# A change to a kernel

A Trainium2 kernel in raw Bass. Each change is traced through the code before it is run; then its result is given, and at the end why.

## The inputs

From the reference program:

~~~python
kernel_name = 'mk_perceiver_d1_seqx_r4_e59c96'
~~~

The reference program's inputs, by name, type and shape:

~~~text
x: float32 [2, 256, 256]
ctx_1024: float32 [2, 4096, 256]
itok_BxS_0_255: int32 [2, 256]
L0_xattn_Wqkv: float32 [4, 768, 256]
L0_xattn_bqkv: float32 [4, 768]
L0_xattn_Wo: float32 [4, 256, 256]
L0_xattn_bo: float32 [4, 256]
L0_xattn_Wq_c: float32 [4, 256, 256]
L0_xattn_Wkv_c: float32 [4, 512, 256]
L0_xattn_Wo_c: float32 [4, 256, 256]
L0_xattn_Wg: float32 [4, 1024, 256]
L0_xattn_Wu: float32 [4, 1024, 256]
L0_xattn_Wd: float32 [4, 256, 1024]
L0_xattn_n1: float32 [4, 256]
L0_xattn_n2: float32 [4, 256]
L0_xattn_n3: float32 [4, 256]
L0_xattn_nf: float32 [256]
L0_attn_wq: float32 [256, 256]
L0_attn_wkv: float32 [512, 256]
L0_attn_wo: float32 [256, 256]
L0_attn_gamma: float32 [256]
L0_attn_beta: float32 [256]
L0_ffn_w_gate: float32 [1024, 256]
L0_ffn_w_up: float32 [1024, 256]
L0_ffn_w_down: float32 [256, 1024]
~~~

## The kernel

This version passes the check below. Parts that the changes do not touch are left out, as marked.

~~~python
from contextlib import ExitStack
# ... lines 2 to 7 stand in the diff
ACT = mybir.ActivationFunctionType
AX_X = mybir.AxisListType.X
P = 128
B, L, D = 2, 256, 256
H, HD = 16, 16
NL = 4
S_CTX = 4096
LOOKBACK = 128
F = 1024
QT = L // P
KT = D // P
HT = H // KT
FT = F // P
# ... lines 21 to 26 left out
WA_QKV, WA_O, WA_N = 0, KT * 3 * D, KT * 4 * D
WB_Q, WB_KV, WB_O, WB_N = 0, KT * D, KT * 3 * D, KT * 4 * D
WC_G, WC_U, WC_D, WC_N = 0, KT * F, 2 * KT * F, 2 * KT * F + FT * D
# ... lines 30 to 33 left out
NSELF, NCROSS = len(SELF), len(CROSS)
GROUPS = [(0, b, *g) for b in range(B) for g in SELF] + [(1, b, *g) for b in range(B) for g in CROSS]
NG = len(GROUPS)
S0, S1, C0, C1 = 0, NSELF, B * NSELF, B * NSELF + NCROSS
WINDOW = [(blk, k, half) for blk in range(QT) for k in range(KT) for half in range(2)] + [("corner", 0, 0)]
NORMS = 3 * B
SBANKS, PBANKS, DBANKS = 3, 2, 2
LAYER_USES = (
    [u for b in range(B) for u in (f"n0{b}", f"qk{b}0", f"qk{b}1", f"v{b}", f"tq{b}0", f"tq{b}1")]
    + [u for b in range(B) for u in (f"oT{b}", f"wo{b}", f"n1{b}", f"kv{b}", f"qc{b}0", f"qc{b}1")]
    + [u for b in range(B) for u in (f"coT{b}", f"cwo{b}", f"n2{b}")]
# ... lines 45 to 47 left out
    + ["moT0", "mwo0", "fn0", "moT1", "mwo1", "fn1", "gT0", "d0"] + [u for t in range(1, 4) for u in (f"gT{t}", f"d{t}")]
)
# ... lines 50 to 55 stand in the diff
    seen, at = [0] * DBANKS, {}
    for n, u in enumerate(uses):
        at[u] = (n % DBANKS, seen[n % DBANKS])
        seen[n % DBANKS] += 1
    return at, seen
LAYER_AT, LAYER_TOTAL = bank_order(LAYER_USES)
TAIL_AT, _ = bank_order(TAIL_USES)
def perceiver(nc, x_in, ctx_in, seg_in, wa_in, wb_in, wc_in, nrm_in, bias_in, vec_in, wt_in, wf_in, const_in, out):
    stack = ExitStack()
    with stack:
        def sb(name, shape, dt=F32):
            return stack.enter_context(nc.sbuf_tensor(name, shape, dt))
        def ps(name):
            return stack.enter_context(nc.psum_tensor(name, [P, 512], F32))
        def sem(name):
            return stack.enter_context(nc.semaphore(name))
        X0 = sb("X0", [P, 4, D])
        X = sb("X", [P, 4, D])
        hs = sb("hs", [P, 4, D])
        hT = [sb(f"hT{b}", [P, KT, L]) for b in range(B)]
        WAB = sb("WAB", [P, WA_N + WB_N])
        WA, WB = WAB[:, 0:WA_N], WAB[:, WA_N:WA_N + WB_N]
        WC = sb("WC", [P, WC_N])
# ... lines 79 to 85 stand in the diff
        HID = [sb(f"HID{b}", [P, 2 * QT * 2 * D]) for b in range(B)]
        QK = [HID[b][:, 0:QT * 2 * D].rearrange("p (t n) -> p t n", t=QT) for b in range(B)]
        QR = [HID[b][:, QT * 2 * D:].rearrange("p (t n) -> p t n", t=QT) for b in range(B)]
        AT = [HID[b][:, :].rearrange("p (f n) -> p f n", f=FT) for b in range(B)]
        V = [sb(f"V{b}", [P, QT, D]) for b in range(B)]
        QM = [sb(f"QM{b}", [P, KT, HT, L]) for b in range(B)]
        kTs = [sb(f"kTs{b}", [P, KT, L]) for b in range(B)]
# ... lines 93 to 97 left out
        oT = [sb(f"oT{b}", [P, KT, L]) for b in range(B)]
        CT = sb("CT", [P, KT, B, P])
        CTg = sb("CTg", [P, KT, P])
# ... lines 101 to 107 stand in the diff
        rstd = sb("rstd", [P, NORMS, QT])
        mhalf = sb("mhalf", [P, QT])
# ... lines 110 to 125 left out
        few = sb("few", [1, 8])
        cnt = sb("cnt", [1, NBLK - 1])
# ... lines 128 to 135 stand in the diff
        mv = sb("mv", [P, 8, QT, 2])
        lve = sb("lve", [P, 8, QT])
# ... lines 138 to 140 left out
        awsum = sb("awsum", [P, 3])
        negmagic = sb("negmagic", [P, 1])
# ... lines 143 to 152 stand in the diff
        psS = [ps(f"psS{i}") for i in range(SBANKS)]
        psP = [ps(f"psP{i}") for i in range(PBANKS)]
        psO = ps("psO")
        psD = [ps(f"psD{i}") for i in range(DBANKS)]
        QB = [psP, psS[0:2]]
        c_ld, x_ld, seg_ld, vec_ld = sem("c_ld"), sem("x_ld"), sem("seg_ld"), sem("vec_ld")
        wa_ld, wb_ld, wc_ld, nrm_ld, bias_ld = sem("wa_ld"), sem("wb_ld"), sem("wc_ld"), sem("nrm_ld"), sem("bias_ld")
        wt_ld, wf_ld, ct_ld, g_ct_ld = sem("wt_ld"), sem("wf_ld"), sem("ct_ld"), sem("g_ct_ld")
        d_full = [sem(f"d_full{i}") for i in range(DBANKS)]
        d_free = [sem(f"d_free{i}") for i in range(DBANKS)]
        consts_set = sem("consts_set")
        nb_set = sem("nb_set")
        few_done = sem("few_done")
        x_first = sem("x_first")
        ss_set, ms_set, rstd_set, h_set = (sem(n) for n in ("ss_set", "ms_set", "rstd_set", "h_set"))
        cos_set, sin_set, qr_set = (sem(n) for n in ("cos_set", "sin_set", "qr_set"))
        xbo_set = sem("xbo_set")
        s_full, s_max, s_exp, t_full, t_copied, pv_done = (
            sem(n) for n in ("s_full", "s_max", "s_exp", "t_full", "t_copied", "pv_done"))
# ... lines 172 to 177 stand in the diff
        g_s_full, g_bmax, g_max, g_exp, g_t_full, g_t_copied, g_pv_done = (
            sem(n) for n in ("g_s_full", "g_bmax", "g_max", "g_exp", "g_t_full", "g_t_copied", "g_pv_done"))
        g_dm, g_nmr, g_al, g_lr, g_scaled, g_added = (
            sem(n) for n in ("g_dm", "g_nmr", "g_al", "g_lr", "g_scaled", "g_added"))
        sg_set = sem("sg_set")
        ln_var, ln_rstd = sem("ln_var"), sem("ln_rstd")
        v_step = sem("v_step")
        an_set = sem("an_set")
        ws_full, sig_set, tau_set, wpv_done = sem("ws_full"), sem("sig_set"), sem("tau_set"), sem("wpv_done")
        mo_set = sem("mo_set")
        qg_full, qg_free, qu_full, qu_free = sem("qg_full"), sem("qg_free"), sem("qu_full"), sem("qu_free")
        gq_scale_set, gq_scaled, gq_clamped = sem("gq_scale_set"), sem("gq_scaled"), sem("gq_clamped")
        asum_set, mw_set, tern_set, sgu_set = sem("asum_set"), sem("mw_set"), sem("tern_set"), sem("sgu_set")
        pool_set, tern_step = sem("pool_set"), sem("tern_step")
        xq_set, gq_set = sem("xq_set"), sem("gq_set")
        stored = sem("stored")
# ... lines 194 to 203 left out
        Wkv = WB[:, WB_KV:WB_O].rearrange("p (k n) -> p k n", k=KT)
        Woc = WB[:, WB_O:WB_N].rearrange("p (k n) -> p k n", k=KT)
# ... lines 206 to 212 stand in the diff
        def free_for(l, use):
            k, n = (LAYER_AT if use in LAYER_AT else TAIL_AT)[use]
            return d_free[k], l * LAYER_TOTAL[k] + n + 1
        def emptied(l, use):
            k, n = (LAYER_AT if use in LAYER_AT else TAIL_AT)[use]
            return d_free[k], l * LAYER_TOTAL[k] + n + 2
# ... lines 219 to 238 left out
        def _(sp):
            sp.dma_start(X0[:, :, :], x_in).then_inc(x_ld, 16)
            sp.dma_start(const[:, :], const_in).then_inc(c_ld, 16)
            sp.dma_start(nrm[:, :], nrm_in[0]).then_inc(nrm_ld, 16)
            sp.dma_start(WA, wa_in[0]).then_inc(wa_ld, 16)
            sp.dma_start(bias[:, :], bias_in[0:1, :].broadcast_to([P, 4 * D])).then_inc(bias_ld, 16)
            sp.dma_start(rowI[:, :], seg_in[4 * P:8 * P].rearrange("(a n) -> a n", a=1)).then_inc(seg_ld, 16)
            sp.dma_start(segI[:, :], seg_in[0:4 * P].rearrange("(p t) -> p t", t=4)).then_inc(seg_ld, 16)
            sp.dma_start(CT[:, :, :, :], ctx_in[0]).then_inc(ct_ld, 16)
# ... lines 248 to 254 stand in the diff
            def further_blocks(l, b):
                with sp.If(nx > 0):
                    with sp.Fori(0, nx) as j:
                        sp.wait_ge(g_kv_full, (l * B + b) * nx + j + 1)
                        sp.dma_start(CTg[:, :, :], ctx_in[j + 1][:, :, b, :]).then_inc(g_ct_ld, 16)
            with sp.Fori(0, NL - 1) as l:
                sp.wait_ge(*emptied(l, "v1"))
                sp.wait_ge(xbo_set, (l + 1) * B)
                sp.dma_start(bias[:, :], bias_in[l + 1].rearrange("(a n) -> a n", a=1).broadcast_to([P, 4 * D])).then_inc(bias_ld, 16)
                sp.wait_ge(*filled(l, "wo1"))
                sp.dma_start(WA, wa_in[l + 1]).then_inc(wa_ld, 16)
                for b in range(B):
                    further_blocks(l, b)
                sp.wait_ge(*filled(l, "cwo1"))
                sp.dma_start(WB, wb_in[l + 1]).then_inc(wb_ld, 16)
                sp.wait_ge(*emptied(l, "n21"))
# ... lines 271 to 276 stand in the diff
                sp.wait_ge(*emptied(NL, f"d{t}"))
                sp.dma_start(out[t], X[:, t, :]).then_inc(stored, 16)
            sp.wait_ge(stored, 4 * 16)
        @block.tensor
        def _(pe):
            def transposes(l, use, src, b):
                pe.wait_ge(*free_for(l, use))
                for k in range(KT):
                    for t in range(QT):
                        mm = pe.transpose(bank(use)[:, k * L + t * P:k * L + (t + 1) * P],
# ... lines 287 to 295 left out
            def qkv(l, b, part):
                if part == 0:
                    pe.wait_ge(*emptied(l, f"n0{b}"))
# ... lines 299 to 329 left out
            def scores(l, i):
                cross, b, q, h0, nh, keys = GROUPS[i]
                if i in (S0, S1):
                    pe.wait_ge(*emptied(l, f"tq{b}0"))
                if i in (S0 + 2, S1 + 2):
                    pe.wait_ge(*emptied(l, f"tq{b}1"))
                if i in (C0, C1):
                    pe.wait_ge(mask_set, 1)
                    pe.wait_ge(*emptied(l, f"kv{b}"))
                    pe.wait_ge(*emptied(l, f"qc{b}0"))
                if i in (C0 + 2, C1 + 2):
                    pe.wait_ge(*emptied(l, f"qc{b}1"))
                if i >= SBANKS:
                    pe.wait_ge(s_exp, l * NG + i - SBANKS + 1)
# ... lines 344 to 353 left out
            def pv(l, i):
                cross, b, q, h0, nh, keys = GROUPS[i]
                first = i in (S0, S1, C0, C1)
                if i == S0:
                    pe.wait_ge(*emptied(l, "v0"))
                    pe.wait_ge(y_free, l * B + 1)
                if i == S1:
                    pe.wait_ge(*emptied(l, "v1"))
# ... lines 362 to 380 left out
            def out_proj(l, b, use, W, source):
                pe.wait_ge(*emptied(l, source))
# ... lines 383 to 386 left out
            def cross_q(l, b):
                pe.wait_ge(*emptied(l, f"n1{b}"))
                pe.wait_ge(wb_ld, l * 16 + 16)
                for m in range(KT):
                    use = f"qc{b}{m}"
                    pe.wait_ge(*free_for(l, use))
                    project(l, use, 0, lambda k: Wqc[:, k, m * P:(m + 1) * P],
                            lambda k: hT[b][:, k, :]).then_inc(full(use), 1)
# ... lines 395 to 408 left out
            def further_blocks(l, b, nx):
                with pe.If(nx > 0):
                    with pe.Fori(0, nx) as j:
                        c = pe.snap((l * B + b) * nx + j)
                        pe.wait_ge(g_ct_ld, c * 16 + 16)
                        pe.wait_ge(*emptied(l, KV_BANK[b]))
# ... lines 415 to 443 left out
                                mm.then_inc(g_pv_done, 1)
                        pe.wait_ge(g_added, c + 1)
# ... lines 446 to 462 stand in the diff
                    pe.wait_ge(y_free, l * B + 2)
                for t in range(QT):
                    for f in range(FT):
                        mm = pe.matmul(psO[:, t * D:(t + 1) * D], AT[b][:, f, t * P:(t + 1) * P], Wd[:, f, :],
                                       start=(f == 0), stop=(f == FT - 1))
                mm.then_inc(y_full, 1)
            def attention(l, nx):
                between = {
# ... lines 471 to 476 left out
                    C0 + 2: lambda: out_proj(l, 1, "wo1", Wo, "oT1"),
                    C0 + 4: lambda: norm_T(l, 1, 1), C0 + 5: lambda: cross_kv(l, 1), C0 + 6: lambda: cross_q(l, 1),
                    C1 + 2: lambda: out_T(l, 0, "coT0", On[0], con_set, l * B + 1),
# ... lines 480 to 511 left out
                rotated_T(0, 0, k)
            pe.wait_ge(nb_set, 1)
            nx = pe.value_load(NX[0:1, 0:1], min_val=0, max_val=NBLK - 1)
# ... lines 515 to 524 stand in the diff
                        qkv(l + 1, 0, 0)
                        qkv(l + 1, 0, 1)
# ... lines 527 to 530 left out
                down(l, 1)
            attention(NL - 1, nx)
            hidden_0(NL - 1)
            def window_T(b):
                pe.wait_ge(an_set, b + 1)
                transposes(NL, f"an{b}", hs[:, 2 * b:2 * b + 2, :], b)
            def window_q(b):
                pe.wait_ge(wt_ld, 16)
                pe.wait_ge(*emptied(NL, f"an{b}"))
                for m in range(KT):
                    pe.wait_ge(*free_for(NL, f"wq{m}{b}"))
                    project(NL, f"wq{m}{b}", 0, lambda k: Wt[:, 0, k, m * P:(m + 1) * P],
                            lambda k: hT[b][:, k, :]).then_inc(full(f"wq{m}{b}"), 1)
# ... lines 544 to 552 left out
            def window_scores(i):
                b, (blk, k, half) = i // NW, WINDOW[i % NW]
                if i % NW == 0:
                    pe.wait_ge(*emptied(NL, f"wk{b}"))
                    pe.wait_ge(*emptied(NL, f"wq0{b}"))
                if i % NW == 2:
                    pe.wait_ge(*emptied(NL, f"wq1{b}"))
                if i >= SBANKS:
                    pe.wait_ge(sig_set, i - SBANKS + 1)
                S = psS[i % SBANKS]
# ... lines 563 to 570 left out
            def window_pv(i):
                b, (blk, k, half) = i // NW, WINDOW[i % NW]
                if i % NW == 0:
                    pe.wait_ge(*emptied(NL, f"wv{b}"))
                    if b:
                        pe.wait_ge(mo_set, b)
                    else:
                        pe.wait_ge(y_free, NL * B + 1)
# ... lines 579 to 591 left out
            def rounded_T(b):
                pe.wait_ge(xq_set, 2 * b + 2)
                pe.wait_ge(*free_for(NL, f"fn{b}"))
                for k in range(KT):
                    for t in range(QT):
                        mm = pe.transpose(bank(f"fn{b}")[:, :].bitcast(BF16)[:, k * L + t * P:k * L + (t + 1) * P],
                                          xq[:, 2 * b + t, k * P:(k + 1) * P], identB[:, :])
                mm.then_inc(full(f"fn{b}"), 1)
            def quantised_gate_up(t):
                if t == 0:
                    pe.wait_ge(tern_set, 2)
                if t % 2 == 0:
                    pe.wait_ge(*emptied(NL, f"fn{t // 2}"))
                for j in range(2):
# ... lines 606 to 612 stand in the diff
                        mm.then_inc(ready, 1)
            def quantised_down(t):
                pe.wait_ge(gq_set, t + 1)
                pe.wait_ge(*free_for(NL, f"gT{t}"))
                for f in range(FT):
# ... lines 618 to 643 stand in the diff
                       NW + 1: lambda: out_T(NL, 0, "moT0", On[0], mo_set, 1),
                       NW + 2: lambda: out_proj(NL, 0, "mwo0", Wt[:, 3, :, :], "moT0"),
# ... lines 646 to 648 left out
            for i in range(2 * NW):
                if i + 2 < 2 * NW:
                    window_scores(i + 2)
                between.get(i, lambda: None)()
# ... lines 653 to 655 left out
            out_proj(NL, 1, "mwo1", Wt[:, 3, :, :], "moT1")
# ... lines 657 to 664 left out
        def _(act):
            def squares(i, b, ready, value):
                act.wait_ge(ready, value)
                for t in range(QT):
                    a = nc.scalar.activation(hs[:, 2 * b + t, :], X[:, 2 * b + t, :], ACT.Square,
                                             accum_out=ss[:, i * B + b, t:t + 1])
                a.then_inc(ss_set, 1)
# ... lines 672 to 675 left out
            def self_qk(l, b, half):
                use = f"tq{b}1"
                if half == 0:
                    act.wait_ge(*filled(l, use))
                    nc.scalar.activation(kTs[b][:, 1, :], bank(use)[:, L:2 * L], ACT.Copy)
                    masked_q(bank(use)[:, 0:L], b, 1, range(HT // 2))
                else:
                    masked_q(bank(use)[:, 0:L], b, 1, range(HT // 2, HT)).then_inc(free(use), 1)
            def exp(l, i):
# ... lines 685 to 689 left out
                for j in range(nh):
                    s = q * H + h0 + j
                    a = nc.scalar.activation(Pr[:, i % 3, j * keys:(j + 1) * keys],
                                             psS[i % SBANKS][:, j * keys:(j + 1) * keys], ACT.Exp,
                                             bias=nm[:, b, s:s + 1], accum_out=total[:, b, s:s + 1])
                a.then_inc(s_exp, 1)
            def copy_oT(l, b, use):
                act.wait_ge(*filled(l, use))
                a = nc.scalar.activation(oT[b][:, :, :].rearrange("p k n -> p (k n)"), bank(use)[:, :], ACT.Copy)
                a.then_inc(free(use), 1)
            def cross_qm(l, b, half):
                use = f"qc{b}1"
                if half == 0:
                    act.wait_ge(*filled(l, use))
                    masked_q(bank(use)[:, 0:L], b, 1, range(HT // 2))
                else:
                    masked_q(bank(use)[:, 0:L], b, 1, range(HT // 2, HT)).then_inc(free(use), 1)
            def cross_outputs(l, b):
                act.wait_ge(pv_done, l * NG + (C1 if b == 0 else NG))
                nc.scalar.activation(OR[b][:, :, :].rearrange("p t n -> p (t n)"), psO[:, :], ACT.Copy)\
                    .then_inc(or_copied, 1)
            def further_blocks(l, b, nx):
                with act.If(nx > 0):
                    with act.Fori(0, nx) as j:
                        c = act.snap((l * B + b) * nx + j)
                        for i, (q, h0, nh, keys) in enumerate(CROSS):
# ... lines 716 to 718 left out
                            for m in range(nh):
                                s = q * H + h0 + m
                                a = nc.scalar.activation(Pr[:, i % 3, m * P:(m + 1) * P],
                                                         psS[2 * (i % 2)][:, m * P:(m + 1) * P], ACT.Exp,
                                                         bias=nmN[:, b, s:s + 1], accum_out=lB[:, b, s:s + 1])
                            a.then_inc(g_exp, 1)
# ... lines 725 to 736 stand in the diff
                    8: lambda: self_qk(l, 1, 0), 9: lambda: self_qk(l, 1, 1),
                    S1 + 1: lambda: copy_oT(l, 0, "oT0"), S1 + 3: lambda: squares(1, 0, *emptied(l, "wo0")),
# ... lines 739 to 745 stand in the diff
                        exp(l, i)
                        between.get(i, lambda: None)()
                        if last and i in ABS_AT:
                            sum_abs(ABS_AT.index(i))
                    b = int(first == C1)
                    cross_outputs(l, b)
                    further_blocks(l, b, nx)
            def sum_abs(n):
# ... lines 754 to 757 left out
                w, at = n // ABS_CHUNKS, n % ABS_CHUNKS * 512
                nc.scalar.activation(SG[:, :, :].rearrange("p a n -> p (a n)"), WF[:, w, at:at + 512],
                                     ACT.Abs, accum_out=asum[:, n:n + 1]).then_inc(asum_set, 1)
            def hidden_0(l):
                for f in range(FT):
                    gate(l, 0, f)
                    if f == 1:
                        copy_oT(l, 1, "coT1")
                    if f == 3:
                        squares(2, 1, *emptied(l, "cwo1"))
            act.wait_ge(c_ld, 16)
            squares(0, 0, x_first, 1)
# ... lines 770 to 772 left out
            act.wait_ge(nb_set, 1)
            nx = act.value_load(NX[0:1, 0:1], min_val=0, max_val=NBLK - 1)
# ... lines 775 to 784 stand in the diff
            hidden_0(NL - 1)
            def window_qm(b):
                act.wait_ge(*filled(NL, f"wq1{b}"))
                masked_q(bank(f"wq1{b}")[:, 0:L], b, 1).then_inc(free(f"wq1{b}"), 1)
            def window_v(b):
# ... lines 790 to 800 stand in the diff
                    act.wait_ge(qg_full, 2 * t + j + 1)
                    nc.scalar.activation(GR(t)[:, j * 512:(j + 1) * 512], QB[j][0][:, :], ACT.Silu,
                                         scale=sgu[:, t, 0:1]).then_inc(qg_free, 1)
            def scale_hidden(t):
                act.wait_ge(gq_scale_set, t + 1)
                nc.scalar.activation(GU(t), GU(t), ACT.Copy, scale=am2[:, t, 2:3], bias=MAGIC).then_inc(gq_scaled, 1)
            def unbias_hidden(t):
                act.wait_ge(gq_clamped, t + 1)
                nc.scalar.activation(GQ(t), GU(t), ACT.Copy, bias=-MAGIC).then_inc(gq_set, 1)
# ... lines 810 to 824 stand in the diff
                act.wait_ge(ws_full, i + 1)
                if i >= 3:
                    act.wait_ge(tau_set, i - 2)
                nc.scalar.activation(Pr[:, i % 3, 0:n], psS[i % SBANKS][:, 0:n], ACT.Sigmoid).then_inc(sig_set, 1)
                between.get(i, lambda: None)()
            quantised_gates(0)
            copy_oT(NL, 1, "moT1")
# ... lines 832 to 845 left out
        def _(dve):
# ... lines 847 to 851 left out
            def mean_square(l, i, b):
                dve.wait_ge(ss_set, l * NORMS + i * B + b + 1)
                dve.tensor_scalar(ms[:, i * B + b, :], ss[:, i * B + b, :], 1.0 / D, RMS_EPS, ALU.mult, ALU.add)\
                   .then_inc(ms_set, 1)
# ... lines 856 to 861 left out
            def weigh_T(l, i, b):
                use = f"n{i}{b}"
                dve.wait_ge(nrm_ld, l * 16 + 16)
                dve.wait_ge(*filled(l, use))
                for k in range(KT):
                    v = dve.tensor_scalar(hT[b][:, k, :], bank(use)[:, k * L:(k + 1) * L],
                                          nrm[:, i * KT + k:i * KT + k + 1], None, ALU.mult)
                v.then_inc(free(use), 1)
            def biased_qkv(l, b, part):
                if part == 0:
                    dve.wait_ge(bias_ld, l * 16 + 16)
                if part < QT:
                    use = f"qk{b}{part}"
                    dve.wait_ge(*filled(l, use))
                    v = dve.tensor_tensor(QK[b][:, part, :], bank(use)[:, :], bias[:, 0:2 * D], ALU.add)
                else:
                    use = f"v{b}"
                    dve.wait_ge(*filled(l, use))
# ... lines 880 to 882 left out
            def cosines(l, b):
                for t in range(QT):
                    dve.wait_ge(*emptied(l, f"qk{b}{t}"))
# ... lines 886 to 895 left out
            def self_qk(l, b, half):
                use = f"tq{b}0"
                if half == 0:
                    dve.wait_ge(*filled(l, use))
                    dve.tensor_copy(kTs[b][:, 0, :], bank(use)[:, L:2 * L])
                    masked_q(bank(use)[:, 0:L], b, HT // 2)
                else:
                    masked_q(bank(use)[:, 0:L], b, HT // 2, HT // 2).then_inc(free(use), 1)
# ... lines 904 to 923 left out
            def residual(l, b, use):
                dve.wait_ge(*filled(l, use))
                x = X[:, 2 * b:2 * b + 2, :]
                v = dve.tensor_tensor(x, x, tiles(bank(use)[:, :]), ALU.add)
                v.then_inc(free(use), 1)
            def down_residual(l, b):
                dve.wait_ge(y_full, l * B + b + 1)
                x = X[:, 2 * b:2 * b + 2, :]
                dve.tensor_tensor(x, x, tiles(psO[:, :]), ALU.add).then_inc(y_free, 1)
            def cross_qm(l, b, half):
                use = f"qc{b}0"
                if half == 0:
                    dve.wait_ge(*filled(l, use))
                    masked_q(bank(use)[:, 0:L], b, HT // 2)
                else:
                    masked_q(bank(use)[:, 0:L], b, HT // 2, HT // 2).then_inc(free(use), 1)
            def cross_kv(l, b):
                use = f"kv{b}"
                dve.wait_ge(*filled(l, use))
                dve.tensor_copy(KV[b][:, :], bank(use)[:, :]).then_inc(free(use), 1)
            def cross_out(l, b):
                dve.wait_ge(or_copied, l * B + b + 1)
                divide(heads(OR[b][:, :, :]), lR[:, b, :], b, crl_set, l * B + b + 1, con_set)
# ... lines 947 to 951 left out
            def further_blocks(l, b, nx):
                with dve.If(nx > 0):
                    with dve.Fori(0, nx) as j:
# ... lines 955 to 958 left out
                        dve.tensor_tensor(maskG[:, :, :], mA[:, 0:QT, :], mB[:, 0:QT, :], ALU.add).then_inc(g_mask, 1)
                        dve.wait_ge(g_kv_full, c + 2)
                        dve.tensor_copy(KV[b][:, :], bank(KV_BANK[b])[:, :]).then_inc(g_kv_set, 1)
                        for i in range(NCROSS + 1):
                            if i < NCROSS:
# ... lines 964 to 966 left out
                                dve.tensor_reduce(nmB[:, b, s:s + 4], psS[2 * (i % 2)][:, :].rearrange("p (h k) -> p h k", h=4),
# ... lines 968 to 977 left out
                        dve.wait_ge(g_pv_done, (c + 1) * NCROSS)
                        dve.wait_ge(g_scaled, c + 1)
# ... lines 980 to 990 stand in the diff
                done(v)
                for t in range(QT):
# ... lines 993 to 995 left out
            def layernorm_apply(n, b, src, dst, last):
                dve.wait_ge(ln_rstd, n + 1)
                for t in range(QT):
                    v = dve.tensor_scalar(dst[:, 2 * b + t, :], src[:, 2 * b + t, :], mv[:, n, t, 0:1],
                                          lrs[:, n, t:t + 1], ALU.subtract, ALU.mult)
                last(v)
            def layernorm(n, b, src, dst, last):
                layernorm_stats(n, b, src)
                layernorm_apply(n, b, src, dst, last)
# ... lines 1005 to 1009 left out
            def round_tile(src, t, which, dst, done_set):
                a = (am, am2)[which]
                done(dve.tensor_scalar(src, src, a[:, t, 2:3], MAGIC, ALU.mult, ALU.add))
                done(dve.tensor_scalar(src, src, MAGIC, 127.0, ALU.subtract, ALU.min))
                dve.tensor_scalar(dst, src, -128.0, None, ALU.max).then_inc(done_set, 1)
            def attention(l, nx):
                between = {
                    0: lambda: mean_square(l, 0, 1), 1: lambda: normalise(l, 0, 1), 2: lambda: weigh_T(l, 0, 1),
# ... lines 1018 to 1021 left out
                    S1 + 2: lambda: (dve.wait_ge(xbo_set, l * B + 1), residual(l, 0, "wo0")),
                    S1 + 4: lambda: mean_square(l, 1, 0), S1 + 5: lambda: normalise(l, 1, 0),
                    S1 + 6: lambda: (weigh_T(l, 1, 0), cross_kv(l, 0)),
                    S1 + 7: lambda: cross_qm(l, 0, 0), S1 + 8: lambda: cross_qm(l, 0, 1),
                    C0: lambda: self_out(l, 1),
                    C0 + 2: lambda: (dve.wait_ge(xbo_set, l * B + 2), residual(l, 1, "wo1")),
# ... lines 1028 to 1036 stand in the diff
                    max_(l, first + 1)
                    for i in range(first, end):
# ... lines 1039 to 1041 left out
                        between.get(i, lambda: None)()
                    further_blocks(l, int(first == C1), nx)
            def hidden_0(l):
                cross_out(l, 1)
                for f in range(FT):
                    hidden(l, 0, f)
                    if f == 2:
                        residual(l, 1, "cwo1")
                    if f == 4:
                        mean_square(l, 2, 1)
                    if f == 5:
# ... lines 1053 to 1058 stand in the diff
            dve.sem_inc(g_kv_full, 1)
            dve.wait_ge(x_ld, 16)
            layernorm(0, 0, X0, X, lambda v: v.then_inc(x_first, 1))
            mean_square(0, 0, 0)
            normalise(0, 0, 0)
            layernorm(1, 1, X0, X, lambda v: v.then_inc(x_first, 1))
            weigh_T(0, 0, 0)
# ... lines 1066 to 1078 left out
            done(dve.tensor_scalar(segL[:, :], segF[:, :], float(LOOKBACK), None, ALU.subtract))
            for part in range(3):
                biased_qkv(0, 0, part)
            cosines(0, 0)
            add_sines(0, 0)
            for half in range(2):
                self_qk(0, 0, half)
            compare(0, 4, segL, segF).then_inc(mask_cmp, 1)
            dve.wait_ge(mask_cmp, 1)
            dve.tensor_tensor(maskB[:, :, :], mA[:, :, :], mB[:, :, :], ALU.add).then_inc(mask_set, 1)
            dve.wait_ge(nb_set, 1)
            nx = dve.value_load(NX[0:1, 0:1], min_val=0, max_val=NBLK - 1)
# ... lines 1091 to 1098 stand in the diff
                normalise(l + 1, 0, 0)
                hidden(l, 1, 3)
                weigh_T(l + 1, 0, 0)
# ... lines 1102 to 1112 left out
                down_residual(l, 1)
            attention(NL - 1, nx)
            hidden_0(NL - 1)
            def final_norm(b):
                dve.wait_ge(rstd_set, NL * NORMS + b + 1)
                for t in range(QT):
                    v = dve.scalar_tensor_tensor(hs[:, 2 * b + t, :], X[:, 2 * b + t, :], rstd[:, b, t:t + 1],
                                                 vec[:, 0:D], ALU.mult, ALU.mult)
                done(v)
                x = X0[:, 2 * b:2 * b + 2, :]
                done(dve.tensor_tensor(x, x, hs[:, 2 * b:2 * b + 2, :], ALU.add))
            def window_T(b):
                dve.wait_ge(*filled(NL, f"an{b}"))
                dve.tensor_copy(hT[b][:, :, :].rearrange("p k n -> p (k n)"), bank(f"an{b}")[:, :])\
                   .then_inc(free(f"an{b}"), 1)
            def window_qm(b):
                dve.wait_ge(*filled(NL, f"wq0{b}"))
                masked_q(bank(f"wq0{b}")[:, 0:L], b).then_inc(free(f"wq0{b}"), 1)
            def window_k(b):
                dve.wait_ge(*filled(NL, f"wk{b}"))
# ... lines 1133 to 1137 left out
            def window_stats(b):
                dve.wait_ge(*filled(NL, f"mwo{b}"))
                dve.tensor_tensor(X[:, 2 * b:2 * b + 2, :], hs[:, 2 * b:2 * b + 2, :], tiles(bank(f"mwo{b}")[:, :]), ALU.add)\
                   .then_inc(free(f"mwo{b}"), 1)
                dve.wait_ge(*emptied(NL, f"mwo{b}"))
# ... lines 1143 to 1148 left out
            def round_tokens(b):
# ... lines 1150 to 1160 left out
                for t in ts:
                    dve.tensor_scalar(xq[:, t, :], hs[:, t, :], -128.0, None, ALU.max).then_inc(xq_set, 1)
            def rounded_T(b):
                dve.wait_ge(*filled(NL, f"fn{b}"))
                dve.tensor_copy(xqT[b][:, :, :].rearrange("p k n -> p (k n)"),
                                bank(f"fn{b}")[:, :].bitcast(BF16)[:, 0:KT * L]).then_inc(free(f"fn{b}"), 1)
# ... lines 1167 to 1181 left out
            def output(t):
                dve.wait_ge(gq_scale_set, t + 1)
                dve.wait_ge(*filled(NL, f"d{t}"))
                dve.scalar_tensor_tensor(X[:, t, :], bank(f"d{t}")[:, 0:D], sgu[:, t, 2:3], X0[:, t, :],
                                         ALU.mult, ALU.add).then_inc(free(f"d{t}"), 1)
            dve.wait_ge(*filled(NL, "sum"))
            dve.tensor_reduce(awsum[:, :], bank("sum")[:, 0:3 * ABS_CHUNKS].rearrange("p (w c) -> p w c", w=3), AX_X,
                              ALU.add).then_inc(free("sum"), 1)
            dve.wait_ge(*emptied(NL, "sum"))
# ... lines 1191 to 1202 stand in the diff
            final_norm(1)
            layernorm(3, 1, X0, hs, lambda v: v.then_inc(an_set, 1))
            window_T(1)
            window_qm(1)
# ... lines 1207 to 1209 left out
            layernorm_apply(4, 0, X, hs, done)
            window_residual(0)
            layernorm(5, 0, X0, hs, done)
# ... lines 1213 to 1218 left out
            layernorm_apply(6, 1, X, hs, done)
# ... lines 1220 to 1239 left out
        def _(pool):
# ... lines 1241 to 1252 left out
            def sines(l, b, first=False):
                for t in range(QT):
                    pool.wait_ge(*emptied(l, f"qk{b}{t}"))
                if not first:
                    pool.wait_ge(qr_set, l * B + b)
                    if b == 0:
                        pool.wait_ge(*filled(l - 1, "coT1"))
# ... lines 1260 to 1272 left out
            def further_blocks(l, b, nx):
                with pool.If(nx > 0):
                    nc.gpsimd.tensor_tensor(segR[:, :], segF[:, :], step[:, :], ALU.subtract).then_inc(g_rel, 1)
                    pool.wait_ge(g_rel, 2 * (l * B + b) * (nx + 1) + 1)
                    nc.gpsimd.tensor_tensor(segL[:, :], segR[:, :], look[:, :], ALU.subtract).then_inc(g_rel, 1)
                    with pool.Fori(0, nx) as j:
                        c = pool.snap((l * B + b) * nx + j)
                        pool.wait_ge(g_mask, c + 1)
                        nc.gpsimd.tensor_tensor(segR[:, :], segR[:, :], step[:, :], ALU.subtract).then_inc(g_rel, 1)
                        nc.gpsimd.tensor_tensor(segL[:, :], segL[:, :], step[:, :], ALU.subtract).then_inc(g_rel, 1)
                        pool.wait_ge(or_copied, l * B + b + 1)
                        pool.wait_ge(g_max, (c + 1) * NCROSS)
                        nc.gpsimd.tensor_tensor(dm[:, b, :], nmN[:, b, :], nmR[:, b, :], ALU.subtract).then_inc(g_dm, 1)
# ... lines 1286 to 1324 left out
            nc.gpsimd.tensor_scalar(WF[:, 0, :], WF[:, 0, :], rw[:, 0:1], MAGIC, ALU.mult, ALU.add).then_inc(tern_step, 1)
# ... lines 1326 to 1330 left out
            between = {0: lambda: rsqrt(NL, 0, 1), 2: lambda: ln_rsqrt(3), NW + 3: lambda: ln_rsqrt(4),
# ... lines 1332 to 1373 left out
def kernel(**inputs):
# ... lines 1375 to 1378 left out
    X, A, G = "L0_xattn_", "L0_attn_", "L0_ffn_"
# ... lines 1380 to 1387 left out
    bias = np.concatenate([a[X + "bqkv"], a[X + "bo"]], -1)
# ... lines 1389 to 1401 left out
~~~

## The check

Each version is built for the chip and then run in the instruction-level simulator with its race detector on. The run must end, and the outputs must be finite and agree with the reference within bounds. A version can fail by a data race, a semaphore race, a deadlock, NaN or inf, wrong values, a read of memory that it has not written, or a refusal by the build. The simulator fills memory that was never written with NaN and refuses most reads of bytes that still belong to an earlier tile.

## Change 1, to the kernel above

~~~diff
--- before.py
+++ after.py
@@ -2,6 +2,7 @@
 import concourse.bass as bass
 from concourse import mybir
 F32 = mybir.dt.float32
+F32R = mybir.dt.float32r
 BF16 = mybir.dt.bfloat16
 I32 = mybir.dt.int32
 ALU = mybir.AluOpType
@@ -50,6 +51,7 @@
 KV_BANK = ("qc11", "n20")
 GU_FIRST = (NG - 2) % 3
 NW = len(WINDOW)
+RING = 3
 ABS_CHUNKS = 4
 ABS_AT = [1, 2, 3, 4, 5, 6, 7, 10, S1 + 5, S1 + 9, S1 + 10, S1 + 11]
 def bank_order(uses):
@@ -79,7 +81,11 @@
         nrm = sb("nrm", [P, 3 * KT])
         bias = sb("bias", [P, 4 * D])
         vec = sb("vec", [P, 3 * D])
-        WT = sb("WT", [P, KT * 4 * D])
+        WT = WAB[:, 0:KT * 4 * D]
+        WFH = sb("WFH", [P, RING, 2 * KT * P], F32R)
+        WFL = sb("WFL", [P, RING, 2 * KT * P], F32R)
+        HH = sb("HH", [P, KT, L], F32R)
+        HL = sb("HL", [P, KT, L], F32R)
         const = sb("const", [P, C_N])
         identB = sb("identB", [P, P], BF16)
         causB = sb("causB", [P, P], BF16)
@@ -101,7 +107,7 @@
         KV = [sb(f"KV{b}", [P, 2 * D]) for b in range(B)]
         KC = [KV[b][:, 0:D].rearrange("p (k n) -> p k n", k=KT) for b in range(B)]
         VC = [KV[b][:, D:2 * D] for b in range(B)]
-        OR = [sb(f"OR{b}", [P, QT, D]) for b in range(B)]
+        OR = [HID[b][:, 0:QT * D].rearrange("p (t n) -> p t n", t=QT) for b in range(B)]
         SG = sb("SG", [P, 2, L])
         ss = sb("ss", [P, NORMS, QT])
         ms = sb("ms", [P, NORMS, QT])
@@ -128,8 +134,7 @@
         NX = sb("NX", [1, 1], I32)
         step = sb("step", [P, 4])
         look = sb("look", [P, 4])
-        mA = sb("mA", [P, 4, P])
-        mB = sb("mB", [P, 4, P])
+        mA, mB = (HID[0][:, at * P:(at + 4) * P].rearrange("p (t n) -> p t n", t=4) for at in (4, 8))
         maskB = sb("maskB", [P, 4, P], BF16)
         maskG = sb("maskG", [P, QT, P], BF16)
         bst = sb("bst", [P, 8, QT, 6])
@@ -143,10 +148,10 @@
         WF = sb("WF", [P, 3, 2048])
         mw = sb("mw", [P, 3])
         rw = sb("rw", [P, 3])
-        WQ = WAB[:, 0:3 * 1024].bitcast(BF16).rearrange("p (w n) -> p w n", w=3)
-        xq = mA[:, :, :].rearrange("p t n -> p (t n)").bitcast(BF16).rearrange("p (t n) -> p t n", t=4)
-        xqT = [mB[:, 2 * b:2 * b + 2, :].rearrange("p t n -> p (t n)").bitcast(BF16)
-               .rearrange("p (k n) -> p k n", k=KT) for b in range(B)]
+        WQ = ([WAB[:, (2 + w) * 1024:(3 + w) * 1024].bitcast(BF16) for w in range(2)]
+              + [WC[:, 0:1024].bitcast(BF16)])
+        xq = KV[0][:, :].bitcast(BF16).rearrange("p (t n) -> p t n", t=4)
+        xqT = [KV[1][:, b * 256:(b + 1) * 256].bitcast(BF16).rearrange("p (k n) -> p k n", k=KT) for b in range(B)]
         am = sb("am", [P, 4, 4])
         am2 = sb("am2", [P, 4, 4])
         sgu = sb("sgu", [P, 4, 3])
@@ -172,6 +177,7 @@
         rl_set, on_set = sem("rl_set"), sem("on_set")
         mask_cmp, mask_set = sem("mask_cmp"), sem("mask_set")
         or_copied, crl_set, con_set = sem("or_copied"), sem("crl_set"), sem("con_set")
+        wh_set, wl_set, hh_set, hx_set = (sem(n) for n in ("wh_set", "wl_set", "hh_set", "hx_set"))
         gu_full, hid_set, y_full, y_free = sem("gu_full"), sem("hid_set"), sem("y_full"), sem("y_free")
         g_rel, g_cmp, g_mask, g_kv_full, g_kv_set = (
             sem(n) for n in ("g_rel", "g_cmp", "g_mask", "g_kv_full", "g_kv_set"))
@@ -206,7 +212,12 @@
         Wg = WC[:, WC_G:WC_U].rearrange("p (k n) -> p k n", k=KT)
         Wu = WC[:, WC_U:WC_D].rearrange("p (k n) -> p k n", k=KT)
         Wd = WC[:, WC_D:WC_N].rearrange("p (k n) -> p k n", k=FT)
-        Wt = WT[:, :].rearrange("p (w k n) -> p w k n", w=4, k=KT)
+        Wt = WT.rearrange("p (w k n) -> p w k n", w=4, k=KT)
+        WCt = WC[:, WC_G:WC_D].rearrange("p (m n) -> p m n", m=2 * KT)
+        def w_high(n):
+            return WFH[:, n % RING, :].rearrange("p (m n) -> p m n", m=2 * KT)
+        def w_low(n):
+            return WFL[:, n % RING, :].rearrange("p (m n) -> p m n", m=2 * KT)
         def filled(l, use):
             k, n = (LAYER_AT if use in LAYER_AT else TAIL_AT)[use]
             return d_full[k], l * LAYER_TOTAL[k] + n + 1
@@ -248,7 +259,6 @@
             sp.dma_start(WB, wb_in[0]).then_inc(wb_ld, 16)
             sp.dma_start(WC[:, :], wc_in[0]).then_inc(wc_ld, 16)
             sp.dma_start(vec[:, :], vec_in[0:1, :].broadcast_to([P, 3 * D])).then_inc(vec_ld, 16)
-            sp.dma_start(WT[:, :], wt_in).then_inc(wt_ld, 16)
             sp.dma_start(WF[:, :, :], wf_in).then_inc(wf_ld, 16)
             sp.wait_ge(nb_set, 1)
             nx = sp.value_load(NX[0:1, 0:1], min_val=0, max_val=NBLK - 1)
@@ -271,6 +281,8 @@
                 sp.dma_start(nrm[:, :], nrm_in[l + 1]).then_inc(nrm_ld, 16)
                 sp.wait_ge(y_full, l * B + 2)
                 sp.dma_start(WC[:, :], wc_in[l + 1]).then_inc(wc_ld, 16)
+            sp.wait_ge(*filled(NL - 1, "wo1"))
+            sp.dma_start(WT, wt_in).then_inc(wt_ld, 16)
             for b in range(B):
                 further_blocks(NL - 1, b)
             for t in range(4):
@@ -446,17 +458,22 @@
             def gate_up(l, b, f):
                 n = b * FT + f
                 if f == 0:
-                    pe.wait_ge(*emptied(l, f"n2{b}"))
-                    pe.wait_ge(wc_ld, l * 16 + 16)
+                    pe.wait_ge(hx_set, l * B + b + 1)
+                pe.wait_ge(wl_set, l * B * FT + n + 1)
                 if n >= SBANKS:
                     pe.wait_ge(hid_set, l * B * FT + n - SBANKS + 1)
-                for w, W in enumerate((Wg, Wu)):
+                S = psS[(GU_FIRST + n) % SBANKS]
+                for w in range(2):
                     for k in range(KT):
-                        mm = pe.matmul(psS[(GU_FIRST + n) % SBANKS][:, w * L:(w + 1) * L], W[:, k, f * P:(f + 1) * P],
-                                       hT[b][:, k, :], start=(k == 0), stop=(k == KT - 1))
+                        m = w * KT + k
+                        for j, (wp, hp) in enumerate(((w_high(n), HH), (w_low(n), HH),
+                                                      (w_high(n), HL))):
+                            mm = pe.matmul(S[:, w * L:(w + 1) * L], wp[:, m, :], hp[:, k, :],
+                                           start=(k == 0 and j == 0), stop=(k == KT - 1 and j == 2))
                 mm.then_inc(gu_full, 1)
             def down(l, b):
                 pe.wait_ge(hid_set, l * B * FT + (b + 1) * FT)
+                pe.wait_ge(wc_ld, l * 16 + 16)
                 if b == 0:
                     pe.wait_ge(or_copied, l * B + B)
                 else:
@@ -515,10 +532,9 @@
             with pe.Fori(0, NL - 1) as l:
                 attention(l, nx)
                 hidden_0(l)
+                down(l, 0)
                 for f in range(FT):
                     gate_up(l, 1, f)
-                    if f == 0:
-                        down(l, 0)
                     if f == 3:
                         norm_T(l + 1, 0, 0)
                     if f == 4:
@@ -606,7 +622,7 @@
                     for w, (ready, used) in enumerate(((qg_full, qg_free), (qu_full, qu_free))):
                         if t:
                             pe.wait_ge(used, 2 * t + j - 1)
-                        Wx = WQ[:, w, :].rearrange("p (k n) -> p k n", k=KT)
+                        Wx = WQ[w].rearrange("p (k n) -> p k n", k=KT)
                         for k in range(KT):
                             mm = pe.matmul(QB[j][w][:, :], xqT[t // 2][:, k, (t % 2) * P:(t % 2 + 1) * P],
                                            Wx[:, k, j * 512:(j + 1) * 512], start=(k == 0), stop=(k == KT - 1))
@@ -618,26 +634,24 @@
                     mm = pe.transpose(bank(f"gT{t}")[:, :].bitcast(BF16)[:, f * P:(f + 1) * P],
                                       GQ(t)[:, f * P:(f + 1) * P], identB[:, :])
                 mm.then_inc(full(f"gT{t}"), 1)
-                pe.wait_ge(tern_set, 3)
+                pe.wait_ge(tern_set, 4)
                 pe.wait_ge(*emptied(NL, f"gT{t}"))
                 pe.wait_ge(*free_for(NL, f"d{t}"))
                 for f in range(FT):
                     mm = pe.matmul(bank(f"d{t}")[:, 0:D], GQT(t)[:, f * P:(f + 1) * P],
-                                   WQ[:, 2, f * D:(f + 1) * D], start=(f == 0), stop=(f == FT - 1))
+                                   WQ[2][:, f * D:(f + 1) * D], start=(f == 0), stop=(f == FT - 1))
                 mm.then_inc(full(f"d{t}"), 1)
             pe.wait_ge(asum_set, 3 * ABS_CHUNKS)
             pe.wait_ge(pool_set, 1)
             pe.wait_ge(*free_for(NL, "sum"))
             pe.matmul(bank("sum")[:, 0:3 * ABS_CHUNKS], ones[:, :], asum[:, :], start=True, stop=True)\
               .then_inc(full("sum"), 1)
+            down(NL - 1, 0)
             for f in range(FT):
                 gate_up(NL - 1, 1, f)
-                if f == 0:
-                    down(NL - 1, 0)
-                if f == 5:
+                if f == 6:
                     window_T(0)
-                if f == 6:
-                    window_q(0)
+            window_q(0)
             window_kv(0)
             down(NL - 1, 1)
             between = {5: lambda: window_T(1), 6: lambda: (window_q(1), window_kv(1)),
@@ -725,12 +739,21 @@
                         act.wait_ge(g_dm, c + 1)
                         nc.scalar.activation(al[:, b, :], dm[:, b, :], ACT.Exp).then_inc(g_al, 1)
                         act.wait_ge(g_added, c + 1)
+            def split_high(l, n):
+                if n == 0:
+                    act.wait_ge(wc_ld, l * 16 + 16)
+                if n >= RING:
+                    act.wait_ge(gu_full, l * B * FT + n - RING + 1)
+                f = n % FT
+                nc.scalar.activation(w_high(n), WCt[:, :, f * P:(f + 1) * P], ACT.Copy).then_inc(wh_set, 1)
             def gate(l, b, f):
                 n = b * FT + f
                 act.wait_ge(gu_full, l * B * FT + n + 1)
                 if n >= 2:
                     act.wait_ge(hid_set, l * B * FT + n - 1)
                 nc.scalar.activation(SG[:, n % 2, :], psS[(GU_FIRST + n) % SBANKS][:, 0:L], ACT.Silu).then_inc(sg_set, 1)
+                if n + RING < B * FT:
+                    split_high(l, n + RING)
             def attention(l, nx, last=False):
                 between = {
                     0: lambda: squares(0, 1, y_free, l * B + 1),
@@ -739,7 +762,8 @@
                     S1 + 7: lambda: cross_qm(l, 0, 0), S1 + 8: lambda: cross_qm(l, 0, 1),
                     C0 + 1: lambda: copy_oT(l, 1, "oT1"), C0 + 3: lambda: squares(1, 1, *emptied(l, "wo1")),
                     C0 + 7: lambda: (cross_qm(l, 1, 0), cross_qm(l, 1, 1)),
-                    C1 + 2: lambda: copy_oT(l, 0, "coT0"), C1 + 4: lambda: squares(2, 0, *emptied(l, "cwo0")),
+                    C1 + 2: lambda: (copy_oT(l, 0, "coT0"), split_high(l, 0)), C1 + 3: lambda: split_high(l, 1),
+                    C1 + 4: lambda: squares(2, 0, *emptied(l, "cwo0")), C1 + 5: lambda: split_high(l, 2),
                 }
                 for first, end in ((S0, C1), (C1, NG)):
                     for i in range(first, end):
@@ -775,10 +799,9 @@
             with act.Fori(0, NL - 1) as l:
                 attention(l, nx)
                 hidden_0(l)
+                squares(0, 0, y_free, l * B + 2)
                 for f in range(FT):
                     gate(l, 1, f)
-                    if f == 0:
-                        squares(0, 0, y_free, l * B + 2)
                 for half in range(2):
                     self_qk(l + 1, 0, half)
             attention(NL - 1, nx, last=True)
@@ -790,11 +813,14 @@
                 act.wait_ge(*filled(NL, f"wv{b}"))
                 nc.scalar.activation(V[b][:, :, :].rearrange("p t n -> p (t n)"), bank(f"wv{b}")[:, :], ACT.Copy)\
                   .then_inc(free(f"wv{b}"), 1)
-            def ternary(w):
+            def ternary(n):
+                w, at, size = (n, 0, 2048) if n < 2 else (2, (n - 2) * 1024, 1024)
                 act.wait_ge(tern_step, w + 1)
-                if w == 0:
+                if n == 0:
                     act.wait_ge(*filled(NL - 1, "cwo1"))
-                nc.scalar.activation(WQ[:, w, :], WF[:, w, :], ACT.Sign, bias=negmagic[:, :]).then_inc(tern_set, 1)
+                if n == 2:
+                    act.wait_ge(y_full, NL * B)
+                nc.scalar.activation(WQ[w][:, at:at + size], WF[:, w, at:at + size], ACT.Sign, bias=negmagic[:, :])                  .then_inc(tern_set, 1)
             def quantised_gates(t):
                 act.wait_ge(sgu_set, t // 2 * 2 + 2)
                 for j in range(2):
@@ -810,15 +836,14 @@
             def copy_hidden_T(t):
                 act.wait_ge(*filled(NL, f"gT{t}"))
                 nc.scalar.activation(GQT(t), bank(f"gT{t}")[:, :].bitcast(BF16), ACT.Copy).then_inc(free(f"gT{t}"), 1)
+            squares(0, 0, y_free, (NL - 1) * B + 2)
             for f in range(FT):
                 gate(NL - 1, 1, f)
-                if f == 0:
-                    squares(0, 0, y_free, (NL - 1) * B + 2)
-                if f in (2, 4, 5):
-                    ternary((f - 1) // 2)
+                if f in (3, 5):
+                    ternary((f - 3) // 2)
             window_qm(0)
             window_v(0)
-            between = {0: lambda: squares(0, 1, y_free, NL * B + 1),
+            between = {0: lambda: squares(0, 1, y_free, NL * B + 1), 2: lambda: ternary(2), 3: lambda: ternary(3),
                        6: lambda: window_qm(1), 7: lambda: window_v(1), NW + 1: lambda: copy_oT(NL, 0, "moT0")}
             for i in range(2 * NW):
                 n = 2 * P if WINDOW[i % NW][0] == "corner" else 512
@@ -980,11 +1005,24 @@
                         o = OR[b][:, :, :].rearrange("p t n -> p (t n)")
                         dve.tensor_tensor(o, o, psO[:, :], ALU.add).then_inc(g_added, 1)
                         dve.wait_ge(g_added, c + 1)
+            def split_low(l, n):
+                f = n % FT
+                dve.wait_ge(wh_set, l * B * FT + n + 1)
+                dve.tensor_tensor(w_low(n), WCt[:, :, f * P:(f + 1) * P], w_high(n), ALU.subtract).then_inc(wl_set, 1)
+            def split_tokens(l, b):
+                dve.wait_ge(*emptied(l, f"n2{b}"))
+                if b:
+                    dve.wait_ge(gu_full, l * B * FT + FT)
+                dve.tensor_copy(HH[:, :, :], hT[b][:, :, :]).then_inc(hh_set, 1)
+                dve.wait_ge(hh_set, l * B + b + 1)
+                dve.tensor_tensor(HL[:, :, :], hT[b][:, :, :], HH[:, :, :], ALU.subtract).then_inc(hx_set, 1)
             def hidden(l, b, f):
                 n = b * FT + f
                 dve.wait_ge(sg_set, l * B * FT + n + 1)
                 dve.tensor_tensor(AT[b][:, f, :], SG[:, n % 2, :], psS[(GU_FIRST + n) % SBANKS][:, L:2 * L], ALU.mult)\
                    .then_inc(hid_set, 1)
+                if n + RING < B * FT:
+                    split_low(l, n + RING)
             def layernorm_stats(n, b, src):
                 for t in range(QT):
                     v = dve.bn_stats(bst[:, n, t, :], src[:, 2 * b + t, :])
@@ -1028,9 +1066,10 @@
                     C0 + 3: lambda: (mean_square(l, 1, 1), normalise(l, 1, 1)),
                     C0 + 4: lambda: weigh_T(l, 1, 1), C0 + 5: lambda: cross_kv(l, 1),
                     C0 + 6: lambda: cross_qm(l, 1, 0), C0 + 7: lambda: cross_qm(l, 1, 1),
-                    C1: lambda: cross_out(l, 0), C1 + 3: lambda: residual(l, 0, "cwo0"),
+                    C1: lambda: cross_out(l, 0), C1 + 2: lambda: split_low(l, 0),
+                    C1 + 3: lambda: (residual(l, 0, "cwo0"), split_low(l, 1)),
                     C1 + 4: lambda: (mean_square(l, 2, 0), normalise(l, 2, 0)),
-                    C1 + 5: lambda: weigh_T(l, 2, 0),
+                    C1 + 5: lambda: (weigh_T(l, 2, 0), split_tokens(l, 0)), C1 + 6: lambda: split_low(l, 2),
                 }
                 for first, end in ((S0, C1), (C1, NG)):
                     max_(l, first)
@@ -1053,6 +1092,7 @@
                         normalise(l, 2, 1)
                     if f == 6:
                         weigh_T(l, 2, 1)
+                split_tokens(l, 1)
             dve.sem_inc(d_free[0], 1)
             dve.sem_inc(d_free[1], 1)
             dve.sem_inc(y_free, 1)
@@ -1091,8 +1131,8 @@
             with dve.Fori(0, NL - 1) as l:
                 attention(l, nx)
                 hidden_0(l)
+                down_residual(l, 0)
                 hidden(l, 1, 0)
-                down_residual(l, 0)
                 hidden(l, 1, 1)
                 mean_square(l + 1, 0, 0)
                 hidden(l, 1, 2)
@@ -1191,12 +1231,13 @@
             done(dve.tensor_scalar(mw[:, :], awsum[:, :], 1.0 / (F * D), 1e-5, ALU.mult, ALU.max))
             dve.reciprocal(rw[:, :], mw[:, :]).then_inc(mw_set, 1)
             dve.wait_ge(vec_ld, 16)
-            between = {0: lambda: down_residual(NL - 1, 0), 1: lambda: mean_square(NL, 0, 0), 2: lambda: final_norm(0),
-                       3: lambda: layernorm(2, 0, X0, hs, lambda v: v.then_inc(an_set, 1)), 5: lambda: window_T(0),
-                       6: lambda: window_qm(0)}
+            down_residual(NL - 1, 0)
+            between = {1: lambda: mean_square(NL, 0, 0), 2: lambda: final_norm(0),
+                       3: lambda: layernorm(2, 0, X0, hs, lambda v: v.then_inc(an_set, 1)), 6: lambda: window_T(0)}
             for f in range(FT):
                 hidden(NL - 1, 1, f)
                 between.get(f, lambda: None)()
+            window_qm(0)
             window_k(0)
             down_residual(NL - 1, 1)
             mean_square(NL, 0, 1)
~~~

### Trace

1. Hunks in diff order:
   - F32R name and RING = 3.
   - WT becomes WAB[:, 0:2048]; new WFH, WFL, HH, HL in float32r.
   - OR moves onto HID[b][:, 0:512].
   - mA and mB move onto HID[0], columns 512:1024 and 1024:1536.
   - WQ becomes two slices of WB's columns plus WC[0:1024]; xq and xqT move onto KV.
   - Semaphores wh_set, wl_set, hh_set, hx_set; views WCt, w_high, w_low.
   - SP: the WT load moves behind filled(NL-1,"wo1").
   - PE: gate_up uses three split products; down gains a wc_ld wait and comes before the b=1 gates; tail order and tern_set 4 change.
   - ACT: split_high, squares moved, ternary in four parts.
   - DVE: split_low, split_tokens, down_residual moved, tail order.

2. Space. Added per partition: 6144 + 6144 + 2048 + 2048 = 16384 B. Removed: WT 8192, OR 2 × 2048, mA and mB 2 × 2048, again 16384 B. Net growth is zero.

3. Weight views. WCt has 4 rows of 1024 columns; m = w*KT+k lands on Wg for m = 0,1 and Wu for m = 2,3. The slot view is [P,4,128], matching the 512 allocated. Each PSUM half runs six matmuls, start on the first only. The second half's start clears bits but not data, as the Trainium skill's PSUM page says, and the first half is finished by then. Producers of the float32r operands are ACT and DVE writes of that dtype into SBUF.

4. Does the ring overwrite a slot in use?
   - split_high(n) for n >= 3 waits `gu_full` for n-3. Trip n=3 waits l*16+1, n=10 waits l*16+8, n=15 waits l*16+13.
   - PE's gate n-3 itself waited `wl_set`, so DVE's reading of that high slot is over.
   - split_low(n) waits wh_set l*16+n+1, which carries the same PE completion.
   - At a new layer, ACT has already waited gu_full for n=13, 14, 15 in gate.
   Ordered.

5. Can the new chain lock? Gates 0 to 2 have their splits at C1+2 to C1+6. Gate 3 needs split_low(3), made after hidden 0, which needs split_high(3), made after gate 0. split_tokens(l,1) waits gu_full l*16+8, reached by the b=0 gates alone; PE then runs down(l,0), and gate_up(l,1,0) waits hx_set l*2+2. squares waits y_free l*2+2, supplied by down_residual(l,0), which DVE now issues before hidden(l,1,0). In the tail, gate n=14 needs wl 15 from hidden n=11 (f=3) and hid_set 12. DVE reaches that before window_T at f=6. No cycle appears in printed lines.

6. HH and HL. The copy is followed by a wait on hh_set before it is read back. For b=1, gu_full covers PE's reads of b=0. For the next layer's b=0, DVE has waited sg_set, which ACT raised after the last gates. Closed.

7. Weight aliases. WT covers exactly WA (0:2048), and its load waits for PE's last wo1 product. WQ[0] and WQ[1] lie at 2048:4096, inside WB, and ternary(0) waits for cwo1 of the last layer. WQ[2] overwrites WC[0:1024] after `y_full` NL*B = 8, past every split. The tern_set waits of 2 and 4 agree with four increments. xq at KV[0] and xqT at KV[1] have enough bytes, and cross attention is over by then.

8. OR on HID[b][:, 0:512]. cross_outputs writes it after pv_done, when the rotated q and k were consumed by self-attention. cross_out on DVE reads it before hidden writes AT[b], and between the two DVE waits in residual for the cwo fill, which PE makes after waiting con_set. In between, further_blocks writes mA[:, 0:2] at 512:768 and mB[:, 0:2] at 1024:1280, disjoint from OR[0].

9. The first use of mA and mB differs. In the prologue DVE runs:
   `for half in range(2): self_qk(0, 0, half)`, then `compare(0, 4, segL, segF).then_inc(mask_cmp, 1)`.
   The following `tensor_tensor(maskB, mA, mB, ALU.add)` reads all four blocks of each, so compare fills HID[0] columns 512:1536.

10. Who still uses those columns? QK[0] is 0:1024 and QR[0] is 1024:2048, so mA is QK[0] part 1 and mB is QR[0] tile t=0, all 512 of its columns. QK part 1 is read by cosines on DVE and by pool's sines. add_sines on DVE comes after the sines (its body is left out, but it must consume their result). That side closes.

11. QR[0] is transposed by PE through `rotated_T(0, 0, k)`, once per k, into tq00 and tq01. The body is left out, but the consumers take q from bank[:, 0:L] and k from bank[:, L:2L], one 128-feature chunk per use. Chunk 1 of tile 0 should therefore be columns 1152:1280 and 1408:1536, both inside mB.

12. Does DVE know that tq01 is finished when compare starts? DVE's self_qk has `use = f"tq{b}0"` and waits only `filled(l, use)`; ACT's self_qk handles `tq{b}1`. With two banks, the layer's first uses are n00→0, qk00→1, qk01→0, v0→1, tq00→0, tq01→1. DVE's wait is therefore on d_full[0], third fill, raised by PE after tq00. tq01 raises d_full[1] later. PE completing tq00 says nothing of the later transposes. masked_q only fills QM from PSUM bank 0 as far as its call shows.

13. Could another edge cover it? The other earlier waits in that prologue, for qk00, qk01 and v0 among them, concern work before the transposes. mask_cmp is raised after the write and waited by DVE itself. The bank-1 free count for tq01 comes from ACT, and no printed DVE line waits on it before compare. `nb_set` is waited after the mask. Formerly mA and mB were private tiles, so no such wait was needed, and the diff adds none. DVE's write to mB and PE's tq01 read of QR[0] are unordered. Program timing probably lets PE finish first, because DVE has copies and masking to do, but time is not an order.

14. Weighing. The split ring, token buffers, WT, WQ and OR aliases hold, and no deadlock was found. The mB write over QR[0] against PE's second rotated transpose lacks an order on every schedule, at layer 0, before any output is formed. The left-out bodies of compare, masked_q and add_sines are where an accidental wait could stand. The forecast is a data race reported there.

Verdict before the run: it fails with a data race (chance of passing: 30 in 100).

### Result

The version failed with a data race.

~~~text
RaceCondition: Single-core race (core 0)
WRITE(HID0) without proper synchronization with prior op READ(HID0) which is PE instruction #17, but this WRITE is only synchronized with PE instructions through #16.
Prior Instruction I-278 :  PE Matmult wait:S[d_free1]>=3 out=[dt.float32@psD1_set:[[512, 128], [1, 128]]] in=[dt.float32@const_set:[[600, 128], [1, 128]], dt.float32@HID0_set+1152:[[2048, 128], [1, 128]]] start_tensor_calc=True stop_tensor_calc=True is_transpose=True tile_size=(128, 128) tile_position=(0, 0) 
Current Instruction I-5192 : DVE TensorScalarPtr out=[dt.float32@HID0_set+1152:[[2048, 128], [1, 128]]] in=[dt.float32@const_set+328:[[600, 128], [1, 128]], dt.float32@segL_set+1:[[4, 128], [1, 1]], -1000000000000000000000000000000] op0=AluOpType.is_le reverse0=False op1=AluOpType.mult reverse1=False apply_transpose=False is_tensor_scalar_addr=False is_scalar_tensor_tensor=False is_tensor_tensor_scan=False negate_second_output=False 
~~~

## Trying a fix

Step 13 found this fault. The message's DVE write at `HID0_set+1152` is `compare` filling `mB`; PE #17 is the tq01 transpose of that range, on psD1, while DVE is ordered only through #16. The wait for tq01's fill is missing.

~~~diff
--- before.py
+++ after.py
@@ -1124,4 +1124,5 @@
             for half in range(2):
                 self_qk(0, 0, half)
+            dve.wait_ge(*filled(0, "tq01"))
             compare(0, 4, segL, segF).then_inc(mask_cmp, 1)
             dve.wait_ge(mask_cmp, 1)
~~~

The wait asks d_full1 for 3, the fill that follows tq01's last transpose, so every PE read of QR[0] precedes the mask writes. PE needs bank 1 free for it, which DVE has already granted after v0, so no cycle shows. The later qk10 fill comes after the counted increments. The remaining risk is a second race or a wrong value in the new ring or the moved tiles, where some bodies are left out. Chance of passing: 77 in 100.

The patched version passed the check.

The pass confirms that the added wait orders the mask writes after PE's reads of QR[0], and that no later race, deadlock or wrong value stood behind this one in the simulator on the paths that the run executed; the patched version was not run on a chip. It cures the fault and keeps every part of the change. It gives up the overlap of `compare` with the tq01 transposes.

## Why change 1 failed

The rule that decides the case comes from the message and the code: a write must be ordered after another engine's read of the same bytes. Before the change `sb("mA", [P, 4, P])` and `sb("mB", [P, 4, P])` were tiles apart from `HID[0]`, so the mask needed no wait on PE. The Trainium skill's architecture page calls unsynchronised access a real hazard, so a chip could transpose mask values as q or k.

The trace in hindsight. The forecast was right, and step 12 decided it: DVE waits the third fill of bank 0, while tq01 raises bank 1. The third use of bank 1 agrees with the counts in the message.

Recounted and matching: 16384 B each way, `gu_full` offsets 1, 8 and 13, `wl_set` 15 and `hid_set` 12, `y_full` 8.

Steps 10, 11 and 13 rested on left-out bodies (add_sines, rotated_T, compare). The result settles step 13 and the q column of step 11; the k column 1408 is not in the message. The patched version keeps the split ring and the WT, WQ and OR aliases unchanged, so in the simulator, on the paths that the run executed, those doubts close too, as does the QK part 1 side of step 10. Step 13's remark that PE probably finishes first is not tested by the result.

To carry over. When scratch tiles are moved onto a buffer that another engine still reads, list every reader of those exact columns and check that the new write is ordered, directly or through a chain of waits, after each one's last read. A wait for an earlier fill, such as tq00's here, does not cover the reads that come after it.
